# A change to a kernel

A Trainium2 kernel in raw Bass. Each change is traced through the code before it is run; then its result is given, and at the end why.

## The inputs

From the reference program:

~~~python
kernel_name = 'mk_prb_d2_jaxref_r8_5a176e'
~~~

The reference program's inputs, by name, type and shape:

~~~text
L0_attn_x: float32 [8, 256, 128]
L0_attn_norm_g: float32 [128]
L0_attn_norm_b: float32 [128]
L0_attn_f_Win: float32 [512, 128]
L0_attn_f_convw: float32 [256, 1, 4]
L0_attn_f_convb: float32 [256]
L0_attn_f_Wx: float32 [40, 256]
L0_attn_f_Wdt: float32 [256, 8]
L0_attn_f_bdt: float32 [256]
L0_attn_f_Alog: float32 [256, 16]
L0_attn_f_D: float32 [256]
L0_attn_f_Wout: float32 [128, 256]
L0_attn_b_Win: float32 [512, 128]
L0_attn_b_convw: float32 [256, 1, 4]
L0_attn_b_convb: float32 [256]
L0_attn_b_Wx: float32 [40, 256]
L0_attn_b_Wdt: float32 [256, 8]
L0_attn_b_bdt: float32 [256]
L0_attn_b_Alog: float32 [256, 16]
L0_attn_b_D: float32 [256]
L0_attn_b_Wout: float32 [128, 256]
L0_ffn_W1: float32 [8, 128, 512]
L0_ffn_b1: float32 [8, 512]
L0_ffn_W2: float32 [8, 512, 128]
L0_ffn_b2: float32 [8, 128]
L0_ffn_Wr: float32 [128, 8]
L0_ffn_br: float32 [8]
L0_ffn_gamma: float32 [128]
L0_ffn_beta: float32 [128]
L1_attn_norm1_w: float32 [128]
L1_attn_norm2_w: float32 [128]
L1_attn_g_wq: float32 [128, 128]
L1_attn_g_kv_down: float32 [128, 32]
L1_attn_g_k_up: float32 [32, 32]
L1_attn_g_v_up: float32 [32, 32]
L1_attn_g_wo: float32 [128, 128]
L1_attn_l_wq: float32 [128, 128]
L1_attn_l_wk: float32 [128, 32]
L1_attn_l_wv: float32 [128, 32]
L1_attn_l_wo: float32 [128, 128]
L1_ffn_Wg: float32 [128, 8]
L1_ffn_W1: float32 [8, 128, 512]
L1_ffn_W2: float32 [8, 512, 128]
~~~

## The kernel

This version passes the check below. Parts that the changes do not touch are left out, as marked.

~~~python
from contextlib import ExitStack
import concourse.bass as bass
from concourse import mybir
from concourse.bass import ds
F32 = mybir.dt.float32
BF16 = mybir.dt.bfloat16
F16 = mybir.dt.float16
U32 = mybir.dt.uint32
ALU = mybir.AluOpType
ACT = mybir.ActivationFunctionType
AX = mybir.AxisListType
P = 128
D = 128
SEQS, SEQ = 8, 256
TOK = SEQS * SEQ
TILES = TOK // P
INNER = 256
HALVES = INNER // P
STATES = 16
RANK = 8
TAPS = 4
LN_EPS = 1e-5
RMS_EPS = 1e-6
EXPERTS = 8
HIDDEN = 512
CHUNKS = HIDDEN // P
HEADS, KV, HD = 16, 4, 8
GROUP = HEADS // KV
LAT = 32
WINDOW = 32
VW = 32
CAP = SEQ // EXPERTS
COLS = 512
PAIRS = TOK // COLS
STEPS = 2 * PAIRS
ALL = STEPS * STATES
UNITS = 2 * HALVES
DEEP = 3
DRIVES = 3
B_RING = 4
AHEAD = 3
C_BANKS = 2
PAIRS0 = 2 * SEQS
GROUPS = 2 * SEQS // 2
GT = TILES // 4
QH, KH = GT * HEADS, GT * KV
RING = 4
NPAR = TAPS + 3 + STATES
XROWS = 3 * 2 * STATES + RANK
DT_ROW = 3 * 2 * STATES
PACK = HIDDEN + CHUNKS + HIDDEN
PACK1 = 2 * HIDDEN
MASKED = -30000.0
SIGNALS = [
    "x_loaded0", "x_loaded1", "x_loaded2", "x_loaded3", "consts_loaded", "mamba_weights_loaded", "gate_weights_loaded", "l1_weights_loaded",
    "expert_loaded0", "expert_loaded1", "expert_loaded2", "expert_loaded3", "out_stored",
    "halfconst",
    "spread_ready", "a_ready", "a_exp", "diag_ready", "zero_cols",
    "ln_sum", "ln_centred", "ln_squared", "ln_sum2", "ln_var", "ln_pow", "ln_done", "ln_turned", "ln_copied",
    "side_ready", "side_free",
    "u_copied", "conv_tap", "u_ready", "z_ready", "hi_ready", "mid_ready",
    "bc_part", "bc_ready", "dtr_ready", "dt_abs", "dt_exp", "dt_ln", "dt_ready", "dtu_ready",
    "b_spread", "b_copied", "c_spread", "decay_ready", "drive_ready", "scan_done", "hc_ready", "y_added",
    "gated", "acc_added",
    "pool_mean", "gate_step", "gate_act", "index_ready", "cw_ready",
    "bias_ready", "moe_bias", "e0_up", "e0_gelu", "e0_down", "e0_added", "ln0_step", "ln0_var", "ln0_pow", "ln0_added",
# ... lines 67 to 73 left out
def timeline():
    def events(words):
        names = [word.rstrip("0123456789") for word in words.split()]
        return [(name, *(int(c) for c in word[len(name):])) for name, word in zip(names, words.split())]
    order = events("A00 S00 A01 S01 B00 A02 S02 B01 C00 A03 S03 B02 C01 T00 B03 C02 T01 C03 T02 T03 "
                   "gate0 gate1 gate2 bias up0")
    readers = list(order)
    tensor = {5: "T10", 6: "u00 T11", 7: "u01 T12", 8: "z00 T13", 9: "z01", 11: "x0", 13: "dt00", 15: "dt01"}
    others = {0: "A10 A11", 1: "A12 A13", 2: "S10 S11", 3: "S12 S13 B10 B11", 4: "C10 C11 B12 B13", 5: "T10 C12 C13",
              6: "u00 T11", 7: "u01 T12", 8: "z00 T13", 9: "z01", 10: "setup", 11: "x0", 12: "mid0", 13: "dt00"}
    for p in range(PAIRS0):
        if p + 1 < PAIRS0:
            order.append(("up", p + 1))
        order += events(tensor.get(p, "")) + [("down", p)]
        readers.append(("hidden", p))
        if p == PAIRS0 - 1:
            readers += events("dt01 rates")
        readers += [("down", p)] + events(others.get(p, ""))
    start = len(order)
    for g in range(STEPS):
        slots = {}
        if g:
            slots[7] = ("finish", g - 1)
        if g + 1 < STEPS:
            slots.update({0: ("u", g + 1, 0), 2: ("u", g + 1, 1), 5: ("z", g + 1, 0), 6: ("z", g + 1, 1), 9: ("x", g + 1),
                          10: ("mid", g + 1), 11: ("dt", g + 1, 0), 13: ("dt", g + 1, 1)})
        for j in range(STATES):
            order.append(("spread", g * STATES + j))
            if j in slots:
                order.append(slots[j])
            order.append(("state", g * STATES + j))
    order += [("end",)] + [("finish", STEPS - 1)] + events("T20 T21 T22 T23")
    rest = [ev for ev in order[start:] if ev[0] != "spread"]
    k = 0
    while k + 1 < len(rest):
        if rest[k][0] != "state" and rest[k + 1][0] == "state":
            rest[k], rest[k + 1] = rest[k + 1], rest[k]
            k += 1
        k += 1
    last = rest.index(("end",))
    rest[last:] = events("A20 S20 A21 S21") + [("end",)] + events("A22 B20 C20 S22 B21 C21") + \
        [("finish", STEPS - 1)] + events("T20 A23 S23 T21 B22 C22 T22 B23 C23 T23")
    return order, readers + rest
ORDER, READERS = timeline()
STAGE = {kind: {ev: n for n, ev in enumerate(ev for ev in (ORDER if kind == "T" else READERS) if ev[0] == kind)}
         for kind in "ASBCT"}
SIDE = {ev: n for n, ev in enumerate(ev for ev in ORDER if ev[0] in ("gate", "u", "z", "x", "dt", "finish"))}
def attention_timeline():
    slots = {}
    def put(at, *ev):
        slots.setdefault(at, []).append(ev)
# ... lines 125 to 145 left out
BLOCKS = ((0, 0), (1, 1), (0, 1))
UNITS1 = 2 * SEQS * len(BLOCKS) * KV // 2
AT_ORDER, AT_READERS = attention_timeline()
FILL = AT_READERS[:AT_READERS.index(("unit", 0))]
assert set(FILL) == set(AT_ORDER[:len(FILL)])
AT_ORDER, AT_READERS = AT_ORDER[len(FILL):], AT_READERS[len(FILL):]
LATER = FILL[4:]
FILL_AT = {e: LATER[2 * (e - 1):2 * e if e < EXPERTS - 1 else None] for e in range(1, EXPERTS)}
TURN = {ev: n for n, ev in enumerate(ev for ev in FILL + AT_ORDER if ev[0] in ("turn", "back"))}
PREP = {ev: n for n, ev in enumerate(ev for ev in FILL + AT_ORDER if ev[0] in ("T", "L", "Q", "K", "O1", "O2"))}
def build(nc, a, out):
    with ExitStack() as ctx:
        def sb(name, shape, dt=F32):
            return ctx.enter_context(nc.sbuf_tensor(name, shape, dt))
        sem = {name: ctx.enter_context(nc.semaphore(name)) for name in SIGNALS}
        ps = ctx.enter_context(nc.psum_tensor("ps", [P, 8, 512], F32))
# ... lines 162 to 171 left out
        ident = sb("ident", [P, P])
        cols = sb("cols", [P, 4])
        par = sb("par", [P, 2, HALVES, NPAR])
        diagD = sb("diagD", [P, 2, HALVES, P])
# ... lines 176 to 179 left out
        def sb(name, shape, dt=F32):
            return l0.enter_context(nc.sbuf_tensor(name, shape, dt))
# ... lines 182 to 187 left out
        u_s = sb("u_s", [P, 2, HALVES, COLS])
        z_s = sb("z_s", [P, 2, HALVES, COLS])
        dt = sb("dt", [P, 2, HALVES, COLS])
        dtu = sb("dtu", [P, 2, HALVES, COLS])
        dt_a = sb("dt_a", [P, COLS])
        dt_b = sb("dt_b", [P, COLS])
        dtr = sb("dtr", [P, COLS])
        bc = sb("bc", [96, 2, COLS], BF16)
        bc_rest = sb("bc_rest", [96, COLS])
        bc_mid = sb("bc_mid", [96, COLS], BF16)
        b_sb = sb("b_sb", [P, B_RING, COLS])
        w_r = sb("w_r", [P, EXPERTS])
        br = sb("br", [SEQS, EXPERTS])
        b2 = sb("b2", [EXPERTS, D])
        gb = sb("gb", [P, 2, D])
        small = sb("small", [SEQS, 16, EXPERTS])
        iota8 = sb("iota8", [SEQS, EXPERTS])
        pooled = sb("pooled", [P, SEQS])
        index = sb("index", [SEQS, EXPERTS], U32)
        ones8 = sb("ones8", [SEQS, P])
        cwT = sb("cwT", [EXPERTS, SEQS])
        wdiag = sb("wdiag", [SEQS, SEQS, 2])
        cw = sb("cw", [P, 2 * SEQS])
        seqstat = sb("seqstat", [P, 2, 4, 2])
        e0 = ExitStack()
        wbuf = e0.enter_context(nc.sbuf_tensor("wbuf", [P, RING, PACK], F32))
        hT = e0.enter_context(nc.sbuf_tensor("hT", [P, 2, CHUNKS, SEQ], F32))
        e0.close()
        drive = sb("drive", [P, DRIVES * HALVES, COLS])
        decay = sb("decay", [P, DEEP * HALVES, COLS])
        h = sb("h", [P, UNITS, COLS])
        hc = sb("hc", [P, DEEP * HALVES, COLS])
        yg = sb("yg", [P, HALVES, COLS])
        l0.close()
        def sb(name, shape, dt=F32):
            return ctx.enter_context(nc.sbuf_tensor(name, shape, dt))
        rope = sb("rope", [P, 2, 2, 2 * D])
        rope_k = sb("rope_k", [P, 2, 2, GT * KV * HD])
        masks = sb("masks", [P, 3, P], F16)
        ident16 = sb("ident16", [P, P], F16)
        w_q = sb("w_q", [P, 2, D])
        w_kvd = sb("w_kvd", [P, LAT])
        w_kvu = sb("w_kvu", [LAT, 2 * KV * HD])
        w_kv = sb("w_kv", [P, 2 * KV * HD])
        w_o = sb("w_o", [P, 2, D])
        w_g = sb("w_g", [P, EXPERTS])
        tri = sb("tri", [P, 2, P], F16)
        iota32 = sb("iota32", [P, CAP])
# ... lines 236 to 241 left out
        ks = sb("ks", [P, 2, KH, 4, HD], F16)
        qT = sb("qT", [P, 2, GROUP, SEQ], F16)
        kT = sb("kT", [P, 2, SEQ], F16)
        v_ring = sb("v_ring", [P, 2, GT, KV, VW])
        avT = sb("avT", [P, 2, COLS])
        den = sb("den", [P, 2, HEADS])
        latT = sb("latT", [LAT, TOK])
        route = sb("route", [P, 6, TILES, EXPERTS])
        rstat = sb("rstat", [P, 4, TILES])
        mask16 = sb("mask16", [P, TILES, EXPERTS], F16)
        slot = sb("slot", [P, TILES, EXPERTS, CAP])
        slotT = sb("slotT", [P, 2, TILES, P])
        xe = sb("xe", [P, SEQS, EXPERTS, CAP])
        eo = slot[:].rearrange("p t e c -> p (t e c)")[:, 0:SEQS * 2 * D].rearrange("p (b s d) -> p b s d", b=SEQS, s=2)
        probs = sb("probs", [P, 3, KV, COLS])
        wbuf1 = sb("wbuf1", [P, RING, PACK1])
        hT1 = probs[:].rearrange("p n g c -> p (n g c)")[:, 0:2 * CHUNKS * SEQ].rearrange("p (r c n) -> p r c n", r=2, c=CHUNKS)
        heads = moe
        B_BANK, C_BANK, Y_BANK, SIDE_BANK = 0, 1, 3, 7
        PREP_BANK, TURN_BANK, AV_BANK = 6, 7, 4
        BACK_BANK = TURN_BANK
        side = ps[:, SIDE_BANK, :]
        block = ctx.enter_context(nc.Block())
        def after(eng, name, count):
            if not (isinstance(count, int) and count <= 0):
                eng.wait_ge(sem[name], count)
        def seqs(t):
            return t.rearrange("p (b t) -> p b t", t=SEQ)
        @block.sync
        def _(sp):
            for k in range(4):
                rows = slice(4 * k, 4 * k + 4)
                sp.dma_start(x_sb[:, rows], a["x"].rearrange("(t p) d -> p t d", p=P)[:, rows]) \
                    .then_inc(sem[f"x_loaded{k}"], 16)
            sp.dma_start(ident[:], a["ident"]).then_inc(sem["consts_loaded"], 16)
            sp.dma_start(cols[:], a["cols"]).then_inc(sem["consts_loaded"], 16)
            sp.dma_start(par[:], a["par"]).then_inc(sem["consts_loaded"], 16)
# ... lines 279 to 309 left out
        def _(pool):
# ... lines 311 to 313 left out
            def drive_state(N):
                for half in range(HALVES):
                    after(pool, "b_copied", N + 1)
                    after(pool, "scan_done", 2 * (N - DRIVES) + half + 1)
                    pool.tensor_tensor(drive[:, 2 * (N % DRIVES) + half], dtu[:, N // STATES % 2, half], b_sb[:, N % B_RING], ALU.mult) \
                        .then_inc(sem["drive_ready"], 1)
            for ev in READERS:
                if ev[0] == "B":
                    rows = slice(4 * ev[2], 4 * ev[2] + 4)
                    pool.wait_ge(sem["ln_var"], STAGE["B"][ev] + 1)
                    pool.tensor_tensor(stat[:, 3, rows], stat[:, 2, rows], halfc[:, rows], ALU.pow).then_inc(sem["ln_pow"], 1)
                elif ev[:2] == ("C", 2):
                    rows = slice(4 * ev[2], 4 * ev[2] + 4)
                    pool.wait_ge(sem["ln_pow"], STAGE["B"]["B", 2, ev[2]] + 1)
                    pool.wait_ge(sem["ln_centred"], STAGE["A"]["A", 2, ev[2]] + 1)
                    pool.tensor_tensor(xn[:, rows], xm[:, rows], stat[:, 3, rows].unsqueeze(2).broadcast_to([P, 4, D]), ALU.mult) \
                        .then_inc(sem["ln_done"], 1)
                elif ev[0] == "state":
                    N = ev[1]
                    if N == 0:
                        pool.wait_ge(sem["dtu_ready"], HALVES)
                        pool.wait_ge(sem["e0_down"], PAIRS0)
                        for first in range(DRIVES - 1):
                            drive_state(first)
                    M = N + DRIVES - 1
                    if M < ALL:
                        if M % STATES == 0:
                            pool.wait_ge(sem["dtu_ready"], HALVES * (M // STATES + 1))
                        drive_state(M)
                elif ev[0] == "dt":
# ... lines 344 to 350 left out
                elif ev[0] == "down" and ev[1] % 2:
                    b = ev[1] // 2
                    pool.wait_ge(sem["ln0_var"], b + 1)
                    pool.tensor_tensor(seqstat[:, b % 2, 3], seqstat[:, b % 2, 2], halfc[:, 0:2], ALU.pow) \
                        .then_inc(sem["ln0_pow"], 1)
            pool.wait_ge(sem["ln_done"], STAGE["C"]["C", 2, 3] + 1)
            pool.memset(v_ring[:], 0.0).then_inc(sem["ones_ready"], 1)
            pool.wait_ge(sem["ones_ready"], 1)
# ... lines 359 to 365 left out
        def _(act):
            act.preload_act_table_set("natural_log_exp_and_others")
            def norm_part(ev):
                kind, use, k = ev
                rows, toks = slice(4 * k, 4 * k + 4), slice(k * 512, (k + 1) * 512)
                if kind == "S":
                    act.wait_ge(sem["ln_centred"], STAGE["A"]["A", use, k] + 1)
                    act.activation(sq[:, rows], xm[:, rows], ACT.Square).then_inc(sem["ln_squared"], 1)
                elif kind == "T":
                    act.wait_ge(sem["ln_turned"], STAGE["T"][ev] + 1)
                    if use != 1:
                        act.activation(xnT[:, toks], ps[:, k], ACT.Copy).then_inc(sem["ln_copied"], 1)
                    else:
                        act.activation(xmT[:, toks], ps[:, 6], ACT.Identity,
                                       scale=cols[:, 0:1], bias=cols[:, 1:2]).then_inc(sem["ln_copied"], 1)
            def gelu(p):
                after(act, "e0_down", p - 1)
                for c in range(CHUNKS):
                    act.wait_ge(sem["e0_up"], 2 * p + c // 2 + 1)
                    act.activation(hT[:, p % 2, c], ps[:, 2 * (p % 2) + c // 2, (c % 2) * SEQ:(c % 2 + 1) * SEQ], ACT.Gelu,
                                   bias=wbuf[:, p % RING, HIDDEN + c:HIDDEN + c + 1]).then_inc(sem["e0_gelu"], 1)
            def side_part(ev):
                kind, g, half = (*ev, 0)[:3]
# ... lines 389 to 396 left out
                elif kind == "z" and half == 0:
                    after(act, "gated", HALVES * (g - 1))
                    act.activation(z_s[:, g % 2, 0], side, ACT.Copy).then_inc(sem["side_free"], 1)
                elif kind == "z":
                    act.activation(z_s[:, g % 2, 1], side, ACT.Silu).then_inc(sem["side_free"], 1)
                    act.wait_ge(sem["side_free"], SIDE["z", g, 0] + 1)
                    act.activation(z_s[:, g % 2, 0], z_s[:, g % 2, 0], ACT.Silu).then_inc(sem["z_ready"], 1)
                    act.wait_ge(sem["conv_tap"], 3 * HALVES * (g + 1))
                    act.activation(u_s[:, g % 2], conv[:], ACT.Silu).then_inc(sem["u_ready"], 1)
                    if g:
                        act.preload_act_table_set("natural_log_exp_and_others")
                elif kind == "x":
                    act.activation(dtr[DT_ROW:DT_ROW + RANK], ps[DT_ROW:DT_ROW + RANK, SIDE_BANK], ACT.Copy) \
                        .then_inc(sem["dtr_ready"], 1)
                    after(act, "c_spread", STATES * (g - 1))
                    act.activation(bc[:, g % 2], ps[0:96, SIDE_BANK], ACT.Copy).then_inc(sem["hi_ready"], 1)
                else:
                    n = HALVES * g + half
# ... lines 415 to 424 left out
            def mid(g):
                act.wait_ge(sem["side_free"], SIDE["x", g] + 1)
                after(act, "bc_ready", g)
                act.activation(bc_mid[:], bc_rest[:], ACT.Copy).then_inc(sem["mid_ready"], 1)
            def copy_b(N):
                after(act, "b_spread", N + 1)
                after(act, "drive_ready", 2 * (N - B_RING) + 2)
                act.activation(b_sb[:, N % B_RING], ps[:, B_BANK], ACT.Copy).then_inc(sem["b_copied"], 1)
            def state(N):
                g, j = N // STATES, N % STATES
                lo = 0 if g >= PAIRS else 1
                if j == 0:
                    act.wait_ge(sem["dt_ready"], HALVES * (g + 1))
                    act.wait_ge(sem["a_ready"], 1)
                if N == 0:
                    for first in range(AHEAD):
                        copy_b(first)
                for half in range(HALVES):
                    turned = N - PAIRS * STATES
                    if N == 0:
                        act.wait_ge(sem["zero_cols"], 1)
                    elif 0 <= turned < DEEP:
                        act.wait_ge(sem["zero_cols"], 2 + 2 * turned + half)
                    after(act, "scan_done", 2 * (N - DEEP) + half + 1)
                    act.activation(seqs(decay[:, 2 * (N % DEEP) + half])[:, :, lo:lo + SEQ - 1],
                                   seqs(dt[:, g % 2, half])[:, :, lo:lo + SEQ - 1],
                                   ACT.Exp, scale=negA[:, g // PAIRS, half, j:j + 1]).then_inc(sem["decay_ready"], 1)
                    if half == 0 and N + AHEAD < ALL:
                        copy_b(N + AHEAD)
            def gate():
                act.wait_ge(sem["gate_step"], 2)
                act.activation(small[:, 2], small[:, 1], ACT.Exp).then_inc(sem["gate_act"], 1)
                act.wait_ge(sem["gate_step"], 6)
                act.activation(small[:, 9, 0:1], small[:, 8, 0:1], ACT.Exp).then_inc(sem["gate_act"], 1)
            for ev in READERS:
                if ev[0] == "state":
                    state(ev[1])
                elif ev[0] in ("u", "z", "x", "dt"):
                    side_part(ev)
                elif ev[0] in "ASBCT":
                    norm_part(ev)
                elif ev[0] == "mid":
                    mid(ev[1])
# ... lines 468 to 474 left out
            def prepare(ev):
# ... lines 476 to 479 left out
                if kind == "rms":
                    if l:
                        act.wait_ge(sem["prep_free"], PREP["O2", k] + 1)
                    else:
                        act.wait_ge(sem["ln_done"], STAGE["C"]["C", 2, k] + 1)
                    act.activation(sq[:, rows], (acc if l else xn)[:, rows], ACT.Square).then_inc(sem["rms_sq"], 1)
                elif kind == "T":
# ... lines 487 to 509 left out
                elif kind == "split":
                    act.wait_ge(sem["qk_normed"], G + 1)
                    if G >= 2:
                        act.wait_ge(sem["turn_q"], TURN["turn", 2 * G - 3, 2] + 1)
                    act.activation(qs[:, r, :, 0:2], qk[:, r, 0:QH].unsqueeze(2).broadcast_to([P, QH, 2, HD]), ACT.Copy) \
                        .then_inc(sem["qk_hi"], 1)
# ... lines 516 to 545 left out
            def exps(U):
                t = U // 2
                heads_u = slice(2 * (U % 2), 2 * (U % 2) + 2)
                act.wait_ge(sem["scores_ready"], U + 1)
                after(act, "av_done", t - 2)
                if t >= 3 * SEQS and BLOCKS[t % 3] == (0, 1):
                    keys, width = slice(P - WINDOW, P), GROUP * WINDOW
                else:
                    keys, width = slice(0, P), COLS
                act.activation(probs[keys, t % 3, heads_u, 0:width], ps[keys, heads_u, 0:width], ACT.Exp,
                               scale=HD ** -0.5).then_inc(sem["probs_ready"], 1)
            def copy_av(n):
                act.wait_ge(sem["av_done"], 3 * (n // 2) + (3 if n % 2 else 1))
                if n >= 2:
                    act.wait_ge(sem["turn_q"], TURN["back", n - 2] + 1)
                act.activation(avT[:, n % 2], ps[:, AV_BANK + n % 2], ACT.Copy).then_inc(sem["av_copied"], 1)
            for ev in AT_READERS:
                if ev[0] == "unit":
                    exps(ev[1])
                elif ev[0] == "copy":
                    copy_av(ev[1])
                elif ev[0] not in ("turn", "back", "average"):
                    prepare(ev)
        @block.vector
        def _(dve):
            def setup():
                dve.wait_ge(sem["consts_loaded"], 48)
                dve.tensor_tensor(spreadf[:], ident[0:96, 0:32], ident[0:96, 32:64], ALU.add).then_inc(sem["spread_ready"], 1)
                dve.wait_ge(sem["spread_ready"], 1)
                dve.tensor_tensor(spread_w[:], spreadf[:], ident[0:96, 64:96], ALU.add).then_inc(sem["spread_ready"], 1)
                for dr in range(2):
                    for half in range(HALVES):
                        dve.tensor_scalar(diagD[:, dr, half], ident[:], par[:, dr, half, TAPS + 2:TAPS + 3], None,
                                          ALU.mult).then_inc(sem["diag_ready"], 1)
            def rates():
                dve.wait_ge(sem["a_exp"], 1)
                dve.tensor_scalar(negA[:], negA[:], -1.0, None, ALU.mult).then_inc(sem["a_ready"], 1)
                dve.wait_ge(sem["e0_down"], PAIRS0)
                zero_boundary(slice(0, DEEP * HALVES), 0)
            def norm_part(ev):
                kind, use, k = ev
                n = STAGE[kind][ev]
                rows = slice(4 * k, 4 * k + 4)
                src, dst = ((x_sb, xn), (xn, xm), (x_sb, xn))[use]
                def over(t):
                    return t.unsqueeze(2).broadcast_to([P, 4, D])
                if kind == "A":
                    if use == 0:
                        dve.wait_ge(sem[f"x_loaded{k}"], 16)
                    elif use == 1:
                        dve.wait_ge(sem["ln_done"], STAGE["C"]["C", 0, k] + 1)
                    else:
                        dve.wait_ge(sem["side_free"], SIDE["finish", PAIRS + k] + 1)
                    dve.tensor_reduce(stat[:, 0, rows], src[:, rows], AX.X, ALU.add).then_inc(sem["ln_sum"], 1)
                    dve.wait_ge(sem["ln_sum"], 2 * n + 1)
                    dve.tensor_scalar(stat[:, 1, rows], stat[:, 0, rows], 1.0 / D, None, ALU.mult).then_inc(sem["ln_sum"], 1)
                    dve.wait_ge(sem["ln_sum"], 2 * n + 2)
                    dve.tensor_tensor(xm[:, rows], src[:, rows], over(stat[:, 1, rows]), ALU.subtract) \
                        .then_inc(sem["ln_centred"], 1)
                elif kind == "B":
                    dve.wait_ge(sem["ln_squared"], STAGE["S"]["S", use, k] + 1)
                    dve.tensor_reduce(stat[:, 0, rows], sq[:, rows], AX.X, ALU.add).then_inc(sem["ln_sum2"], 1)
                    dve.wait_ge(sem["ln_sum2"], n + 1)
                    dve.tensor_scalar(stat[:, 2, rows], stat[:, 0, rows], 1.0 / D, LN_EPS, ALU.mult, ALU.add) \
                        .then_inc(sem["ln_var"], 1)
                elif kind == "C" and use < 2:
                    dve.wait_ge(sem["ln_pow"], STAGE["B"]["B", use, k] + 1)
                    dve.wait_ge(sem["ln_centred"], STAGE["A"]["A", use, k] + 1)
                    dve.tensor_tensor(dst[:, rows], xm[:, rows], over(stat[:, 3, rows]), ALU.mult).then_inc(sem["ln_done"], 1)
                elif kind == "T" and use == 0:
                    dve.wait_ge(sem["ln_copied"], STAGE["T"][ev] + 1)
                    dve.tensor_reduce(pooled[:, 2 * k:2 * k + 2], seqs(xnT[:, k * 512:(k + 1) * 512]), AX.X, ALU.add) \
                        .then_inc(sem["pool_mean"], 1)
            def side_part(ev):
                kind, g, half = (*ev, 0)[:3]
                dr = g // PAIRS
                if kind == "u":
# ... lines 623 to 625 left out
                    for k in range(1, TAPS):
                        if dr == 0:
                            to, of = slice(k, SEQ), slice(0, SEQ - k)
                        else:
                            to, of = slice(0, SEQ - k), slice(k, SEQ)
                        c = seqs(conv[:, half])[:, :, to]
                        after(dve, "conv_tap", 3 * n + k - 1)
                        dve.scalar_tensor_tensor(out=c, in0=seqs(u_raw[:, half])[:, :, of],
                                                 scalar=par[:, dr, half, TAPS - 1 - k:TAPS - k], in1=c,
                                                 op0=ALU.mult, op1=ALU.add).then_inc(sem["conv_tap"], 1)
                elif kind == "x":
                    dve.wait_ge(sem["hi_ready"], g + 1)
                    dve.tensor_tensor(bc_rest[:], ps[0:96, SIDE_BANK], bc[:, g % 2], ALU.subtract) \
                        .then_inc(sem["side_free"], 1)
                elif kind == "mid":
                    dve.wait_ge(sem["mid_ready"], g + 1)
                    dve.tensor_copy(bc[32:64, g % 2], bc_mid[32:64]).then_inc(sem["bc_part"], 1)
                    dve.tensor_tensor(bc[64:96, g % 2], bc_rest[64:96], bc_mid[64:96], ALU.subtract) \
                        .then_inc(sem["bc_ready"], 1)
                elif kind == "dt":
                    dve.wait_ge(sem["dt_ln"], HALVES * g + half + 1)
                    after(dve, "decay_ready", STATES * HALVES * (g - 1))
                    dve.tensor_tensor(dt[:, g % 2, half], dt_a[:], dt_b[:], ALU.add).then_inc(sem["dt_ready"], 1)
            def scan(N, half):
                q = 2 * N + half
                k = 2 * (N % 2) + half
                dve.wait_ge(sem["decay_ready"], q + 1)
                dve.wait_ge(sem["drive_ready"], q + 1)
                after(dve, "hc_ready", q - UNITS + 1)
                turn = slice(None, None, -1) if N // STATES >= PAIRS else slice(None)
                dve.tensor_tensor_scan(h[:, k, turn], decay[:, 2 * (N % DEEP) + half, turn], drive[:, 2 * (N % DRIVES) + half, turn], 0.0,
                                       ALU.mult, ALU.add).then_inc(sem["scan_done"], 1)
            def times_c(N, half):
                q = 2 * N + half
                k = 2 * (N % 2) + half
                dve.wait_ge(sem["scan_done"], q + 1)
                dve.wait_ge(sem["c_spread"], N + 1)
                after(dve, "y_added", q - DEEP * HALVES + 1)
                dve.tensor_tensor(hc[:, 2 * (N % DEEP) + half], h[:, k], ps[:, C_BANK + N % C_BANKS], ALU.mult).then_inc(sem["hc_ready"], 1)
            def zero_boundary(slots, col):
                dve.memset(decay[:, slots].rearrange("p k (b t) -> p k b t", t=SEQ)[:, :, :, col:col + 1], 0.0) \
                    .then_inc(sem["zero_cols"], 1)
            def state(N):
                if N == 0:
                    dve.wait_ge(sem["zero_cols"], 1)
                last = PAIRS * STATES - DEEP <= N < PAIRS * STATES
                scan(N, 0)
                if N:
                    times_c(N - 1, 1)
                if N > STATES and N % STATES == 4:
                    gate_y(N // STATES - 1)
                scan(N, 1)
                for half in range(HALVES):
                    if last:
                        dve.wait_ge(sem["scan_done"], 2 * N + half + 1)
                        zero_boundary(slice(2 * (N % DEEP) + half, 2 * (N % DEEP) + half + 1), SEQ - 1)
                times_c(N, 0)
            def gate_y(g):
                for half in range(HALVES):
                    dve.wait_ge(sem["y_added"], STATES * HALVES * (g + 1) - 1 + half)
                    if g:
                        dve.wait_ge(sem["side_ready"], SIDE["finish", g - 1] + 1)
                    dve.tensor_tensor(yg[:, half], ps[:, Y_BANK + 2 * (g % 2) + half], z_s[:, g % 2, half], ALU.mult) \
                        .then_inc(sem["gated"], 1)
            def finish(ev):
                g = ev[1]
                rows = slice(4 * (g % PAIRS), 4 * (g % PAIRS) + 4)
                dve.wait_ge(sem["side_ready"], SIDE[ev] + 1)
                if g >= PAIRS:
                    dve.wait_ge(sem["side_free"], SIDE["finish", g - PAIRS] + 1)
                else:
                    dve.wait_ge(sem["ln0_added"], SEQS)
                dve.tensor_tensor((x_sb if g >= PAIRS else acc)[:, rows], acc[:, rows],
                                  side.rearrange("p (t d) -> p t d", d=D), ALU.add).then_inc(sem["side_free"], 1)
            def gate():
                step = [0]
                def link(ins):
                    step[0] += 1
                    ins.then_inc(sem["gate_step"], 1)
                    dve.wait_ge(sem["gate_step"], step[0])
                s = small
                dve.wait_ge(sem["gate_weights_loaded"], 96)
                dve.wait_ge(sem["side_ready"], SIDE["gate", 0] + 1)
                dve.scalar_tensor_tensor(out=s[:, 0], in0=side[0:SEQS, 0:EXPERTS], scalar=1.0 / SEQ, in1=br[:],
                                         op0=ALU.mult, op1=ALU.add).then_inc(sem["side_free"], 1)
                dve.wait_ge(sem["side_free"], SIDE["gate", 0] + 1)
# ... lines 712 to 734 left out
            def gate_copy(k):
                dve.wait_ge(sem["side_ready"], SIDE["gate", k] + 1)
                if k == 1:
                    dve.tensor_copy(cwT[:], side[0:EXPERTS, 0:SEQS]).then_inc(sem["side_free"], 1)
                else:
                    dve.tensor_copy(cw[:], side[:, 0:2 * SEQS]).then_inc(sem["side_free"], 1)
# ... lines 741 to 753 left out
            def pair(p):
# ... lines 755 to 758 left out
                q = dt[:, 1, r, 0:SEQ].rearrange("p (t d) -> p t d", d=D)
                dve.wait_ge(sem["e0_down"], p + 1)
                after(dve, "e0_added", p)
                dve.scalar_tensor_tensor(out=m if k else rows, in0=ps[:, 4 + k, 0:2 * D].rearrange("p (t d) -> p t d", d=D),
                                         scalar=cw[:, p:p + 1], in1=rows, op0=ALU.mult, op1=ALU.add) \
                    .then_inc(sem["e0_added"], 1)
                if k == 0:
                    return
                st = seqstat[:, r]
                def over(t):
                    return t.unsqueeze(2).broadcast_to([P, 2, D])
                def link(k, ins):
                    ins.then_inc(sem["ln0_step"], 1)
                    dve.wait_ge(sem["ln0_step"], 8 * b + k)
                dve.wait_ge(sem["e0_added"], p + 1)
                link(1, dve.tensor_reduce(st[:, 0], m, AX.X, ALU.add))
                link(2, dve.tensor_scalar(st[:, 1], st[:, 0], 1.0 / D, None, ALU.mult))
# ... lines 776 to 875 left out
            def link(ins):
                step[0] += 1
                ins.then_inc(sem["r_dve"], 1)
                dve.wait_ge(sem["r_dve"], step[0])
            def per_expert(t):
                return t.unsqueeze(2).broadcast_to([P, TILES, EXPERTS])
# ... lines 882 to 908 left out
            def copy_turned(b, part):
                dve.wait_ge(sem["turn_q"], TURN["turn", b, part] + 1)
                if part == 0:
                    after(dve, "scores_ready", 6 * (b - 1))
                    ins = dve.tensor_copy(kT[:, b % 2], ps[:, TURN_BANK, 0:SEQ])
                else:
                    ins = dve.tensor_copy(qT[:, b % 2, :, (part - 1) * P:part * P],
                                          ps[:, TURN_BANK].rearrange("p (j n) -> p j n", n=P))
                ins.then_inc(sem["turn_copied"], 1)
            def fill(e):
                for ev in FILL_AT.get(e, ()):
                    if ev[0] == "turn":
                        copy_turned(ev[1], ev[2])
                    else:
                        prepare(ev)
            for e in range(EXPERTS):
                dve.wait_ge(sem["e_down"], e + 1)
                dve.tensor_copy(xe[:, :, e], ps[:, 4 + e % 2, 0:SEQ].rearrange("p (b c) -> p b c", c=CAP)).then_inc(sem["e_out"], 1)
                fill(e + 1)
            for k in range(4):
# ... lines 929 to 935 left out
            def head_out(n):
                o = ps[:, BACK_BANK].rearrange("p (j g d) -> p g j d", j=GROUP, g=KV)
                dve.wait_ge(sem["turn_q"], TURN["back", n] + 1)
                if n >= 2:
                    dve.wait_ge(sem["turn_copied"], TURN["back", n - 2] + 1)
                dve.reciprocal(den[:, n % 2].rearrange("p (g j) -> p g j", g=KV), o[:, :, :, HD]) \
                    .then_inc(sem["den_done"], 1)
                dve.wait_ge(sem["den_done"], n + 1)
                dve.tensor_tensor(heads[:, n % TILES].rearrange("p (g j d) -> p g j d", g=KV, j=GROUP),
                                  o[:, :, :, 0:HD],
                                  den[:, n % 2].rearrange("p (g j) -> p g j", g=KV).unsqueeze(3)
                                  .broadcast_to([P, KV, GROUP, HD]), ALU.mult).then_inc(sem["turn_copied"], 1)
# ... lines 948 to 955 left out
        def _(pe):
            def side_free(ev):
                after(pe, "side_free", SIDE[ev])
            pe.wait_ge(sem["consts_loaded"], 48)
            def norm_part(ev):
                _, use, k = ev
                pe.wait_ge(sem["ln_done"], STAGE["C"]["C", use, k] + 1)
                if use == 2:
                    pe.wait_ge(sem["b_copied"], ALL)
                    pe.wait_ge(sem["hc_ready"], HALVES * ALL)
                    pe.wait_ge(sem["gated"], HALVES * (STEPS - 1))
                if use == 1 and k:
                    pe.wait_ge(sem["ln_copied"], STAGE["T"]["T", 1, k - 1] + 1)
                bank = 6 if use == 1 else k
                for t in range(4):
                    last = pe.transpose(ps[:, bank, t * P:(t + 1) * P], (xm if use == 1 else xn)[:, 4 * k + t], ident[:])
                last.then_inc(sem["ln_turned"], 1)
                if use == 2 and k:
                    logits(k - 1)
            def logits(k):
                pe.wait_ge(sem["l1_weights_loaded"], 13 * 16)
                pe.wait_ge(sem["ln_copied"], STAGE["T"]["T", 2, k] + 1)
                for t in range(4 * k, 4 * k + 4):
                    last = pe.matmul(ps[:, 4, t * EXPERTS:(t + 1) * EXPERTS], xnT[:, t * P:(t + 1) * P], w_g[:],
                                     start=True, stop=True)
                return last
            def project(ev):
                kind, g, half = (*ev, 0)[:3]
                dr = g // PAIRS
                toks = slice((g % PAIRS) * COLS, (g % PAIRS + 1) * COLS)
                side_free(ev)
                if kind in "uz":
                    c = (kind == "z") * INNER + half * P
                    pe.wait_ge(sem["mamba_weights_loaded"], 64)
                    pe.wait_ge(sem["ln_copied"], STAGE["T"]["T", 1, g % PAIRS] + 1)
                    last = pe.matmul(side, w_in[:, dr, c:c + P], xmT[:, toks], start=True, stop=True)
                elif kind == "x":
                    pe.wait_ge(sem["u_ready"], g + 1)
                    for h2 in range(HALVES):
                        last = pe.matmul(ps[0:XROWS, SIDE_BANK], w_x[:, dr, h2], u_s[:, g % 2, h2],
                                         start=(h2 == 0), stop=(h2 == HALVES - 1))
                else:
                    pe.wait_ge(sem["dtr_ready"], g + 1)
                    last = pe.matmul(side, w_dt[DT_ROW:DT_ROW + RANK, dr, half * P:(half + 1) * P],
                                     dtr[DT_ROW:DT_ROW + RANK], start=True, stop=True)
                last.then_inc(sem["side_ready"], 1)
            def add_y(N):
                g = N // STATES
                if N % STATES == 0:
                    if N == 0:
                        pe.wait_ge(sem["e0_added"], PAIRS0)
                    after(pe, "gated", HALVES * (g - 1))
                    for half in range(HALVES):
                        pe.matmul(ps[:, Y_BANK + 2 * (g % 2) + half], diagD[:, g // PAIRS, half], u_s[:, g % 2, half],
                                  start=True, stop=True, skip_group_check=True)
                for half in range(HALVES):
                    pe.wait_ge(sem["hc_ready"], 2 * N + half + 1)
                    pe.matmul(ps[:, Y_BANK + 2 * (g % 2) + half], ident[:], hc[:, 2 * (N % DEEP) + half], start=False, stop=True,
                              skip_group_check=True).then_inc(sem["y_added"], 1)
            def spread_b(N):
                g, j = N // STATES, N % STATES
                if j == 0:
                    pe.wait_ge(sem["bc_ready"], g + 1)
                after(pe, "b_copied", N)
                pe.matmul(ps[:, B_BANK], spread_w[:, j:j + 1].broadcast_to([96, P]), bc[:, g % 2],
                          start=True, stop=True).then_inc(sem["b_spread"], 1)
            def spread(N):
                g, j = N // STATES, N % STATES
                if N == 0:
                    pe.wait_ge(sem["spread_ready"], 2)
                    pe.wait_ge(sem["diag_ready"], 4)
                    pe.wait_ge(sem["e0_gelu"], CHUNKS * PAIRS0)
                    for first in range(AHEAD):
                        spread_b(first)
                if N + AHEAD < ALL:
                    spread_b(N + AHEAD)
                after(pe, "hc_ready", 2 * (N - C_BANKS) + 2)
                pe.matmul(ps[:, C_BANK + N % C_BANKS], spread_w[:, STATES + j:STATES + j + 1].broadcast_to([96, P]),
                          bc[:, g % 2], start=True, stop=True).then_inc(sem["c_spread"], 1)
            def finish(ev):
                g = ev[1]
                side_free(ev)
                pe.wait_ge(sem["gated"], HALVES * (g + 1))
                for t in range(4):
                    for half in range(HALVES):
                        last = pe.matmul(side[:, t * D:(t + 1) * D], yg[:, half, t * P:(t + 1) * P],
                                         w_out[:, g // PAIRS, half], start=(half == 0), stop=(half == HALVES - 1))
                last.then_inc(sem["side_ready"], 1)
# ... lines 1044 to 1057 left out
            def up(p):
                r, k = p % RING, p % 2
                x = xnT[:, p // 2 * SEQ:(p // 2 + 1) * SEQ]
                pe.wait_ge(sem[f"expert_loaded{r}"], 16 * (p // RING + 1))
                after(pe, "e0_gelu", CHUNKS * (p - 1))
                for c in range(CHUNKS):
                    last = pe.matmul(ps[:, 2 * k + c // 2, (c % 2) * SEQ:(c % 2 + 1) * SEQ],
                                     wbuf[:, r, c * P:(c + 1) * P], x, start=True, stop=True)
                    if c % 2:
                        last.then_inc(sem["e0_up"], 1)
            def down(p):
                r, k = p % RING, p % 2
                bank = ps[:, 4 + k]
                after(pe, "e0_added", p - 1)
                if p == 0:
                    pe.wait_ge(sem["moe_bias"], 2)
                for t in range(2):
                    for c in range(CHUNKS):
                        if t == 0:
                            pe.wait_ge(sem["e0_gelu"], CHUNKS * p + c + 1)
                        last = pe.matmul(bank[:, t * D:(t + 1) * D], hT[:, k, c, t * P:(t + 1) * P],
                                         wbuf[:, r, HIDDEN + CHUNKS + c * D:HIDDEN + CHUNKS + (c + 1) * D],
                                         start=(c == 0), stop=(c == CHUNKS - 1))
                last.then_inc(sem["e0_down"], 1)
            def bias():
                pe.wait_ge(sem["side_free"], SIDE["gate", 2] + 1)
                for b in range(SEQS):
                    last = pe.matmul(ps[:, 4 + b // 4, (b % 4) * D:(b % 4 + 1) * D], cwT[:, b:b + 1].broadcast_to([EXPERTS, P]),
                                     b2[:], start=True, stop=True)
                last.then_inc(sem["bias_ready"], 1)
            for ev in ORDER:
                if ev[0] == "spread":
                    spread(ev[1])
                elif ev[0] == "state":
                    if ev[1] >= DEEP:
                        add_y(ev[1] - DEEP)
                elif ev[0] in ("u", "z", "x", "dt"):
                    project(ev)
                elif ev[0] == "finish":
                    finish(ev)
                elif ev[0] == "end":
                    for N in range(ALL - DEEP, ALL):
                        add_y(N)
                elif ev[0] == "T":
                    norm_part(ev)
                elif ev[0] == "gate":
                    gate(ev)
                elif ev[0] == "bias":
                    bias()
                elif ev[0] == "up":
                    up(ev[1])
                elif ev[0] == "down":
                    down(ev[1])
            def prepare(ev):
                kind, G = ev
                l, k = G // 4, G % 4
                bank = ps[:, PREP_BANK]
                after(pe, "prep_free", PREP[ev])
                if kind == "T":
                    pe.wait_ge(sem["rms_done"], G + 1)
                elif kind == "O1":
                    pe.wait_ge(sem["turn_copied"], TURN["back", GT * (G + 1) - 1] + 1)
                if kind == "L":
                    last = pe.matmul(ps[0:LAT, PREP_BANK], w_kvd[:], xmT[:, k * GT * P:(k + 1) * GT * P], start=True, stop=True)
                else:
                    for t in range(GT):
                        tile = slice((GT * k + t) * P, (GT * k + t + 1) * P)
                        if kind in ("T", "O1"):
                            last = pe.transpose(bank[:, t * P:(t + 1) * P], (xm if kind == "T" else heads)[:, GT * k + t], ident[:])
# ... lines 1127 to 1139 left out
            pe.matmul(ps[:, 5, 64:128], tri[:, 1], mask16[:, 0::2], start=True, stop=False)
            pe.matmul(ps[:, 5, 64:128], tri[:, 0], mask16[:, 1::2], start=False, stop=True).then_inc(sem["r_pe"], 1)
            prepare(("Q", 0))
            pe.wait_ge(sem["r_dve"], 13)
# ... lines 1144 to 1149 left out
            for k in range(8):
# ... lines 1151 to 1157 left out
                last.then_inc(sem["d_turn"], 1)
            def turn(b, part):
                G, r = b // 2, b // 2 % 2
                first = 2 * (b % 2)
# ... lines 1162 to 1175 left out
            def up(e):
                pe.wait_ge(sem[f"expert_loaded{e % RING}"], 16 * (PAIRS0 // RING + e // RING + 1))
                after(pe, "e_gelu", CHUNKS * (e - 1))
                for c in range(CHUNKS):
                    last = pe.matmul(ps[:, 2 * (e % 2) + c // 2, (c % 2) * SEQ:(c % 2 + 1) * SEQ],
                                     wbuf1[:, e % RING, c * P:(c + 1) * P], xe[:, :, e],
                                     start=True, stop=True)
                    if c % 2:
                        last.then_inc(sem["e_up"], 1)
            def down(e):
                pe.wait_ge(sem["e_gelu"], CHUNKS * (e + 1))
                after(pe, "e_out", e - 1)
                for c in range(CHUNKS):
                    last = pe.matmul(ps[:, 4 + e % 2, 0:SEQ], wbuf1[:, e % RING, HIDDEN + c * D:HIDDEN + (c + 1) * D],
                                     hT1[:, e % 2, c], start=(c == 0), stop=(c == CHUNKS - 1))
                last.then_inc(sem["e_down"], 1)
# ... lines 1192 to 1216 left out
            def scores(U):
# ... lines 1218 to 1222 left out
                if t % 3 < 2:
                    pe.wait_ge(sem["turn_copied"], TURN["turn", b, 1 + t % 3] + 1)
                after(pe, "probs_ready", U - 1)
                near = slice(P - WINDOW, P)
# ... lines 1227 to 1260 left out
            def turn_back(n):
                pe.wait_ge(sem["av_copied"], n + 1)
                after(pe, "turn_copied", TURN["back", n])
                for j in range(GROUP):
                    last = pe.transpose(ps[:, BACK_BANK, j * P:(j + 1) * P], avT[:, n % 2, j * P:(j + 1) * P], ident[:])
                last.then_inc(sem["turn_q"], 1)
# ... lines 1267 to 1279 left out
    def mamba(p):
        w = {k: np.asarray(v[f"L0_attn_{p}_{k}"]) for k in ("Win", "convw", "convb", "Wx", "Wdt", "bdt", "Alog", "D", "Wout")}
        per = np.concatenate([w["convw"][:, 0], w["convb"][:, None], w["bdt"][:, None], w["D"][:, None], w["Alog"]], 1)
        bc = w["Wx"][RANK:].T
        return {
            "par": per.reshape(HALVES, P, NPAR).transpose(1, 0, 2),
            "w_in": w["Win"].T,
            "w_x": np.concatenate([bc, bc, bc, w["Wx"][:RANK].T], 1).reshape(HALVES, P, XROWS).transpose(1, 0, 2),
            "w_dt": w["Wdt"].T,
            "w_out": w["Wout"].T.reshape(HALVES, P, D).transpose(1, 0, 2),
        }
# ... lines 1291 to 1313 left out
def constants():
# ... lines 1315 to 1319 left out
    for base in (1000000.0, 10000.0):
# ... lines 1321 to 1324 left out
        ropes.append([np.tile(t, (1, HEADS)).reshape(2, P, D).transpose(1, 0, 2).reshape(P, 2 * D) for t in (cos, sin)])
# ... lines 1326 to 1337 left out
def kernel(**inputs):
# ... lines 1339 to 1344 left out
    for name, a in layouts(inputs).items():
        a = _np.ascontiguousarray(a)
        arrays[f"in_{name}"] = a
        args[name] = nc.dram_tensor(f"in_{name}", a.shape, _mybir.dt.from_np(a.dtype), kind="ExternalInput").ap()
    out = nc.dram_tensor("out", (TOK, D), F32, kind="ExternalOutput").ap()
# ... lines 1350 to 1353 left out
~~~

## The check

Each version is built for the chip and then run in the instruction-level simulator with its race detector on. The run must end, and the outputs must be finite and agree with the reference within bounds. A version can fail by a data race, a semaphore race, a deadlock, NaN or inf, wrong values, a read of memory that it has not written, or a refusal by the build. The simulator fills memory that was never written with NaN and refuses most reads of bytes that still belong to an earlier tile.

## Change 1, to the kernel above

~~~diff
--- before.py
+++ after.py
@@ -35,7 +35,8 @@
 STEPS = 2 * PAIRS
 ALL = STEPS * STATES
 UNITS = 2 * HALVES
-DEEP = 3
+DEEP = 4
+LAG = 2
 DRIVES = 3
 B_RING = 4
 AHEAD = 3
@@ -214,7 +215,6 @@
         hT = e0.enter_context(nc.sbuf_tensor("hT", [P, 2, CHUNKS, SEQ], F32))
         e0.close()
         drive = sb("drive", [P, DRIVES * HALVES, COLS])
-        decay = sb("decay", [P, DEEP * HALVES, COLS])
         h = sb("h", [P, UNITS, COLS])
         hc = sb("hc", [P, DEEP * HALVES, COLS])
         yg = sb("yg", [P, HALVES, COLS])
@@ -257,7 +257,7 @@
         wbuf1 = sb("wbuf1", [P, RING, PACK1])
         hT1 = probs[:].rearrange("p n g c -> p (n g c)")[:, 0:2 * CHUNKS * SEQ].rearrange("p (r c n) -> p r c n", r=2, c=CHUNKS)
         heads = moe
-        B_BANK, C_BANK, Y_BANK, SIDE_BANK = 0, 1, 3, 7
+        B_BANK, C_BANK, Y_BANK, DECAY_BANK, SIDE_BANK = 0, 1, 3, 5, 7
         PREP_BANK, TURN_BANK, AV_BANK = 6, 7, 4
         BACK_BANK = TURN_BANK
         side = ps[:, SIDE_BANK, :]
@@ -440,13 +440,12 @@
                     for first in range(AHEAD):
                         copy_b(first)
                 for half in range(HALVES):
-                    turned = N - PAIRS * STATES
                     if N == 0:
                         act.wait_ge(sem["zero_cols"], 1)
-                    elif 0 <= turned < DEEP:
-                        act.wait_ge(sem["zero_cols"], 2 + 2 * turned + half)
-                    after(act, "scan_done", 2 * (N - DEEP) + half + 1)
-                    act.activation(seqs(decay[:, 2 * (N % DEEP) + half])[:, :, lo:lo + SEQ - 1],
+                    elif N == PAIRS * STATES:
+                        act.wait_ge(sem["zero_cols"], 2 + half)
+                    after(act, "scan_done", 2 * (N - 1) + half + 1)
+                    act.activation(seqs(ps[:, DECAY_BANK + half])[:, :, lo:lo + SEQ - 1],
                                    seqs(dt[:, g % 2, half])[:, :, lo:lo + SEQ - 1],
                                    ACT.Exp, scale=negA[:, g // PAIRS, half, j:j + 1]).then_inc(sem["decay_ready"], 1)
                     if half == 0 and N + AHEAD < ALL:
@@ -580,8 +579,9 @@
             def rates():
                 dve.wait_ge(sem["a_exp"], 1)
                 dve.tensor_scalar(negA[:], negA[:], -1.0, None, ALU.mult).then_inc(sem["a_ready"], 1)
-                dve.wait_ge(sem["e0_down"], PAIRS0)
-                zero_boundary(slice(0, DEEP * HALVES), 0)
+                dve.wait_ge(sem["e0_added"], PAIRS0)
+                dve.wait_ge(sem["ln_copied"], STAGE["T"]["T", 1, PAIRS - 1] + 1)
+                zero_boundary(slice(0, HALVES), 0)
             def norm_part(ev):
                 kind, use, k = ev
                 n = STAGE[kind][ev]
@@ -653,7 +653,7 @@
                 dve.wait_ge(sem["drive_ready"], q + 1)
                 after(dve, "hc_ready", q - UNITS + 1)
                 turn = slice(None, None, -1) if N // STATES >= PAIRS else slice(None)
-                dve.tensor_tensor_scan(h[:, k, turn], decay[:, 2 * (N % DEEP) + half, turn], drive[:, 2 * (N % DRIVES) + half, turn], 0.0,
+                dve.tensor_tensor_scan(h[:, k, turn], ps[:, DECAY_BANK + half, turn], drive[:, 2 * (N % DRIVES) + half, turn], 0.0,
                                        ALU.mult, ALU.add).then_inc(sem["scan_done"], 1)
             def times_c(N, half):
                 q = 2 * N + half
@@ -662,30 +662,30 @@
                 dve.wait_ge(sem["c_spread"], N + 1)
                 after(dve, "y_added", q - DEEP * HALVES + 1)
                 dve.tensor_tensor(hc[:, 2 * (N % DEEP) + half], h[:, k], ps[:, C_BANK + N % C_BANKS], ALU.mult).then_inc(sem["hc_ready"], 1)
-            def zero_boundary(slots, col):
-                dve.memset(decay[:, slots].rearrange("p k (b t) -> p k b t", t=SEQ)[:, :, :, col:col + 1], 0.0) \
+            def zero_boundary(halves, col):
+                dve.memset(ps[:, DECAY_BANK + halves.start:DECAY_BANK + halves.stop].rearrange("p k (b t) -> p k b t", t=SEQ)[:, :, :, col:col + 1], 0.0) \
                     .then_inc(sem["zero_cols"], 1)
             def state(N):
                 if N == 0:
                     dve.wait_ge(sem["zero_cols"], 1)
-                last = PAIRS * STATES - DEEP <= N < PAIRS * STATES
+                last = N == PAIRS * STATES - 1
                 scan(N, 0)
                 if N:
                     times_c(N - 1, 1)
-                if N > STATES and N % STATES == 4:
+                if N > STATES and N % STATES == LAG:
                     gate_y(N // STATES - 1)
                 scan(N, 1)
                 for half in range(HALVES):
                     if last:
                         dve.wait_ge(sem["scan_done"], 2 * N + half + 1)
-                        zero_boundary(slice(2 * (N % DEEP) + half, 2 * (N % DEEP) + half + 1), SEQ - 1)
+                        zero_boundary(slice(half, half + 1), SEQ - 1)
                 times_c(N, 0)
             def gate_y(g):
                 for half in range(HALVES):
                     dve.wait_ge(sem["y_added"], STATES * HALVES * (g + 1) - 1 + half)
                     if g:
                         dve.wait_ge(sem["side_ready"], SIDE["finish", g - 1] + 1)
-                    dve.tensor_tensor(yg[:, half], ps[:, Y_BANK + 2 * (g % 2) + half], z_s[:, g % 2, half], ALU.mult) \
+                    dve.tensor_tensor(yg[:, half], ps[:, Y_BANK + half], z_s[:, g % 2, half], ALU.mult) \
                         .then_inc(sem["gated"], 1)
             def finish(ev):
                 g = ev[1]
@@ -1004,13 +1004,13 @@
                 if N % STATES == 0:
                     if N == 0:
                         pe.wait_ge(sem["e0_added"], PAIRS0)
-                    after(pe, "gated", HALVES * (g - 1))
+                    after(pe, "gated", HALVES * g)
                     for half in range(HALVES):
-                        pe.matmul(ps[:, Y_BANK + 2 * (g % 2) + half], diagD[:, g // PAIRS, half], u_s[:, g % 2, half],
+                        pe.matmul(ps[:, Y_BANK + half], diagD[:, g // PAIRS, half], u_s[:, g % 2, half],
                                   start=True, stop=True, skip_group_check=True)
                 for half in range(HALVES):
                     pe.wait_ge(sem["hc_ready"], 2 * N + half + 1)
-                    pe.matmul(ps[:, Y_BANK + 2 * (g % 2) + half], ident[:], hc[:, 2 * (N % DEEP) + half], start=False, stop=True,
+                    pe.matmul(ps[:, Y_BANK + half], ident[:], hc[:, 2 * (N % DEEP) + half], start=False, stop=True,
                               skip_group_check=True).then_inc(sem["y_added"], 1)
             def spread_b(N):
                 g, j = N // STATES, N % STATES
@@ -1089,14 +1089,14 @@
                 if ev[0] == "spread":
                     spread(ev[1])
                 elif ev[0] == "state":
-                    if ev[1] >= DEEP:
-                        add_y(ev[1] - DEEP)
+                    if ev[1] >= LAG:
+                        add_y(ev[1] - LAG)
                 elif ev[0] in ("u", "z", "x", "dt"):
                     project(ev)
                 elif ev[0] == "finish":
                     finish(ev)
                 elif ev[0] == "end":
-                    for N in range(ALL - DEEP, ALL):
+                    for N in range(ALL - LAG, ALL):
                         add_y(N)
                 elif ev[0] == "T":
                     norm_part(ev)
~~~

### Trace

1. The hunks in order.
 - Constants: `DEEP` 3 to 4, new `LAG = 2`.
 - SBUF: `decay` (6 x 2 KiB) removed; `hc` grows from 6 to 8 slots.
 - Banks: new `DECAY_BANK = 5`, so halves use banks 5 and 6.
 - ACT `state`: Exp goes to `ps[:, DECAY_BANK + half]`, waiting `scan_done` one state back and `zero_cols` 2 and 3 at the turn.
 - DVE `rates`: the wait on `e0_down` becomes waits on `e0_added` and `ln_copied`, then a memset of banks 5 and 6.
 - DVE `scan`, `zero_boundary`, `state`: read and clear PSUM; `gate_y` is called at `LAG`.
 - `gate_y` and PE `add_y`: Y banks 3 and 4 only, `gated` wait `HALVES * g`.
 - PE loop: `add_y` trails by `LAG`, also at `end`.

2. Space and offsets. `decay` gave 12288 bytes per partition; `hc` takes 4096 more, so the total falls. The overlay of `wbuf` (4 x 1028 x 4 = 16448) and `hT` (8192) now reaches into `drive` (12288), `h` (8192) and `hc`. `drive` is written after Pool waits `e0_down` at `PAIRS0`; the first `h` write follows `drive_ready`, so it inherits that wait. What the layer-1 loads overlay, and their waits, is in lines left out.

3. Operand legality. The scan has one PSUM input (decay) and one SBUF input (drive). The Trainium skill's PSUM page allows a VectorE instruction at most one tensor input from PSUM. ACT writes fp32 there and the memset is fp32, so the 4-byte write rule holds. `times_c` still has one PSUM input.

4. Does a single-buffered decay race? For state N, ACT waits `scan_done >= 2*(N-1)+half+1`. N=0 gives a count of -1 or 0, which is skipped. N=1, half 0 waits 1, which is scan(0,0), the reader of bank 5; half 1 waits 2, the reader of bank 6. N=127 waits 253 and 254. The scan waits `decay_ready >= q+1`. Each half has its own bank, so write and read of one bank alternate.

5. Zero columns. Forward Exp writes columns 1..255 and leaves column 0 from the initial memset (`zero_cols` 1). At N=63 `last` holds; the clears of column 255 follow waits on `scan_done` 127 and 128 and give `zero_cols` 2 and 3. ACT at N=64 waits 2 and 3. The memset of bank 5 comes before Exp 64 half 0, and that of bank 6 before half 1, so this closes.

6. Y on two banks: does `gated >= 2*g` lock PE against DVE? Take g=1. PE event 17 does add_y(15), bringing `y_added` to 32. Event 18 issues spread(18) first, then add_y(16), which waits `gated >= 2`. DVE at N=18 runs scan(18,0), times_c(17,1), then gate_y(0), needing `y_added` 31 and 32. times_c(17,1) has q=35 and needs `y_added >= 28`. All are met before PE blocks. For g=7 the same offsets apply at N=114: gate_y(6) needs 223 and 224, supplied by add_y(111) at event 113. gate_y also waits the previous `finish`, which PE issues at slot 7 of the preceding step.

7. hc reuse. times_c(N,0) needs `y_added >= 2N-7`, from add_y(N-4) at event N-2, ahead of spread(N). `end` adds states 126 and 127. This closes. The later users of banks 3 to 6 follow PE's finish of the last step, which waits `gated >= 16`.

8. The memset in `rates`: who used banks 5 and 6 before? The last to use them: expert `down` alternates banks 4 and 5, read by DVE `pair`; the use-1 transposes use bank 6, read by ACT with `ln_copied`. The new waits cover both. Bank 5 really needs the reads finished, so `e0_added` names the right event. The remaining question is whether that count can be reached at this place.

9. Who increments `e0_added`? The printed line is in `pair(p)`: `.then_inc(sem["e0_added"], 1)`, once per p. It is preceded by `after(dve, "e0_added", p)`, so the count is exactly p on entry and p+1 afterwards. `PAIRS0` is 16, so 16 needs pair(15). `pair` is a DVE function, on the same queue as `rates`.

10. Where does `rates` stand? `timeline` builds `readers` as `readers.append(("hidden", p))`, then for `p == PAIRS0 - 1` `readers += events("dt01 rates")`, then `readers += [("down", p)]`. So the end reads hidden15, dt01, rates, down15. The later swapping loop touches only `rest`, not this part.

11. Which event runs pair(15) on DVE? The DVE dispatch is left out. Pool, printed, handles the `pow` of each odd pair under `ev[0] == "down"`; `pair` consumes the `down` result by waiting `e0_down >= p+1`, and `hidden` fits ACT's `gelu`. The old `rates` wait on `e0_down >= 16` also fits: it would be redundant if pair(15), which waits for it, had already run. The printed evidence therefore puts pair(15) at down15, after `rates`.

12. Hand run. After pair(14), `e0_added` = 15. DVE passes dt01, enters `rates`, issues the negA multiply, and stops at `dve.wait_ge(sem["e0_added"], PAIRS0)` with 15 against 16. PE's down(15) needs only `e0_added >= 14`, so it completes and `e0_down` reaches 16; that would have released the old wait. Only pair(15), behind the blocked wait on DVE's in-order stream, supplies the sixteenth. ACT then waits for `zero_cols` and PE's add_y(0) for `e0_added`, so neither can help.

13. The `ln_copied` wait is harmless: T13 is taken by ACT at `others[8]`, earlier in the list.

14. Weighing: the PSUM decay, boundary columns, two-bank Y and lag all close. The moved wait in `rates` asks for an increment that the same engine appears to issue later, a stop on every schedule. The reservation is the unseen DVE dispatch. The forecast is a deadlock before the scan starts.

Verdict before the run: it deadlocks (chance of passing: 13 in 100).

### Result

The version deadlocked.

~~~text
DeadlockException: Deadlock detected!
simulate(): machine quiescent with 17 timeline(s) still parked — deadlock:
  Core 0: DVE waits for an instruction of its own.
  Core 0: DVE is stuck at I-3723 (EventSemaphore, just before kernel.py:666): e0_added (Sem164) is 15 and must be >= 16. DVE I-3727 (TensorScalarPtr, kernel.py:762) would add 1, but comes 3 instructions after this wait, on the same engine.
  Core 0: PE is stuck at I-7075 (Matmult, kernel.py:1020): b_copied (Sem145) is 3 and must be >= 4. ACT I-1479 (Activation, kernel.py:432) would add 1, but comes 1
~~~

## Trying a fix

Step 12 found it: DVE stops in `rates` with `e0_added` at 15 against 16, and the only missing increment is its own I-3727, three instructions later. PE's `b_copied` stop follows from this. The clear must come after `pair(15)`, so `state(0)` takes it with both waits.

~~~diff
--- before.py
+++ after.py
@@ -580,7 +580,4 @@
                 dve.wait_ge(sem["a_exp"], 1)
                 dve.tensor_scalar(negA[:], negA[:], -1.0, None, ALU.mult).then_inc(sem["a_ready"], 1)
-                dve.wait_ge(sem["e0_added"], PAIRS0)
-                dve.wait_ge(sem["ln_copied"], STAGE["T"]["T", 1, PAIRS - 1] + 1)
-                zero_boundary(slice(0, HALVES), 0)
             def norm_part(ev):
                 kind, use, k = ev
@@ -668,4 +665,7 @@
             def state(N):
                 if N == 0:
+                    dve.wait_ge(sem["e0_added"], PAIRS0)
+                    dve.wait_ge(sem["ln_copied"], STAGE["T"]["T", 1, PAIRS - 1] + 1)
+                    zero_boundary(slice(0, HALVES), 0)
                     dve.wait_ge(sem["zero_cols"], 1)
                 last = N == PAIRS * STATES - 1
~~~

In READERS, `down15` precedes state 0, so `e0_added` can reach 16 before the clear. ACT's first Exp still waits for `zero_cols` 1, and DVE needs nothing from that Exp before the clear. `negA` stays early. The Y and lag counts close on a recount. The main risk is a hidden second fault: without `decay`, `h`, `hc` and `yg` sit at lower offsets, and the left-out layer-1 writes over them may wait too little. A pass is more likely than not. Chance of passing: 72 in 100.

The patched version passed the check.

The pass confirms that pair 15 stands before state 0, which the try inferred with the DVE dispatch left out. It also shows no second fault, so the feared left-out writes passed, though no hunk was tested alone; the patched version was not run on a chip. The patch cures the fault. It gives up the early clear: bank 6 could be cleared before pair 15, but bank 5 could not. No other printed wait has this slip.

## Why change 1 failed

The rule, from the code and the message, is that an engine cannot pass a wait whose count can be reached only with an increment later in its own stream. Before the change, `rates` waited for `e0_down`, which PE raises without needing pair 15, and `decay` lay in SBUF, so no read of bank 5 had to finish first. The Trainium skill's PSUM page makes VectorE's queue strict FIFO, so a chip would hang too (not run).

The trace in hindsight. The forecast was right, and steps 9 to 12 decided it. Step 11 rested on the left-out DVE dispatch; the message confirms that order.

Step 12 is false in "PE's add_y(0) for `e0_added`": PE stops earlier, at the matmul of `spread_b`. The required 4 identifies `spread_b(4)`, called from `spread(1)`, while `add_y(0)` comes only at state 2. The counts in steps 2 and 4 to 7 hold on recounting. The pass of the patched version, which keeps the lag, the two-bank Y and the single-buffered decay, fits those steps in the simulator.

To carry over. When a buffer moves to other PSUM banks and a wait is changed to cover the banks' old readers, find which engine raises the new semaphore. If it is the waiting engine, check that the increments which the count needs stand earlier in that engine's own order. If it is another engine, check that it can reach them without anything that stands behind the wait.
